# Audio tower: DCT, two-way state-space scan, experts, windowed attention, sparse head

A Trainium2 kernel in raw Bass, and a series of changes to it. Each change is traced through the code, then its result is given.

The kernel takes `NB` inputs through three stages: a DCT with a two-direction state-space layer in six chunks, then eight experts and windowed attention, then a sparse output head. Each engine has its own instruction stream. In those of PE, ACT, DVE and Pool, `merged` interleaves three Python generators by an order string, so that stage 1 of one input runs beside stage 2 of the previous input and stage 3 of the one before that. SBUF buffers such as `xs`, `lg` and `h2` are allocated once and reused for every input, and PSUM holds the matmul results. SP moves inputs, outputs and the decay rows by DMA. After setup, order between engines comes only from the semaphores in `G`, which rise by a fixed number per input, listed in `COUNTS`.

## The inputs

The reference program's inputs, by name, type and shape:

~~~text
x: float32 [32, 80000]
L0_attn_fwd_Win: float32 [548, 128]
L0_attn_fwd_convw: float32 [288, 4]
L0_attn_fwd_convb: float32 [288]
L0_attn_fwd_dtbias: float32 [4]
L0_attn_fwd_Alog: float32 [4]
L0_attn_fwd_D: float32 [4]
L0_attn_fwd_normw: float32 [256]
L0_attn_fwd_Wout: float32 [128, 256]
L0_attn_bwd_Win: float32 [548, 128]
L0_attn_bwd_convw: float32 [288, 4]
L0_attn_bwd_convb: float32 [288]
L0_attn_bwd_dtbias: float32 [4]
L0_attn_bwd_Alog: float32 [4]
L0_attn_bwd_D: float32 [4]
L0_attn_bwd_normw: float32 [256]
L0_attn_bwd_Wout: float32 [128, 256]
L0_attn_proj_W: float32 [128, 256]
L0_attn_proj_b: float32 [128]
L0_attn_ln_g: float32 [128]
L0_attn_ln_b: float32 [128]
L0_ffn_gate_w: float32 [128, 8]
L0_ffn_gate_b: float32 [8]
L0_ffn_w1: float32 [8, 128, 512]
L0_ffn_b1: float32 [8, 512]
L0_ffn_w2: float32 [8, 512, 128]
L0_ffn_b2: float32 [8, 128]
L1_attn_Wq: float32 [128, 128]
L1_attn_Wk: float32 [128, 128]
L1_attn_bk: float32 [128]
L1_attn_Wv: float32 [128, 128]
L1_attn_pos: float32 [16, 8]
L1_ffn_input_patterns: float32 [512, 128]
L1_ffn_process_input_weights: float32 [256, 512]
L1_ffn_process_values: float32 [256, 64]
L1_ffn_output_input_weights: float32 [512, 64]
L1_ffn_output_patterns: float32 [512, 128]
~~~

## The kernel

This version passes the check below. Parts that the changes do not touch are left out, as marked.

~~~python
from contextlib import ExitStack
import numpy as np
import concourse.bass as bass
from concourse import mybir
ALU = mybir.AluOpType
ACT = mybir.ActivationFunctionType
F32 = mybir.dt.float32
U32 = mybir.dt.uint32
AX = mybir.AxisListType
P = 128
HOP = 128
L = 626
REAL = 625
TILES = 5
W = TILES * P
NS = 16
NH = 4
HD = 64
CH = 6
Q = 105
S = CH * Q
WIN = NS + Q
SC = Q + 1
SE = SC + NS
RING = 4
PAD = 20
UW = PAD + W + 4
TAPS = 4
BC = 48
CW = 2 * P + BC
E = 8
BATCHES = E * TILES // 4
KB = 4
AW = 8
TAIL = AW - 1
NI, NP_, NO = 512, 256, 512
K1, K2, K3 = 64, 128, 64
EPS = 1e-5
GONE = -3.0e38
HQ = S // 2
HALF_UNITS = 20
DA_UNIT = 8
DA_AT = 352
LAYOUT = [
# ... lines 45 to 52 left out
SETUP = [("wconv", 2 * CW), ("convw", 2 * TAPS * CW), ("wout", 4 * P), ("projT", 2 * P)]
AT, COLS, SETUP_COLS = {}, 0, 0
# ... lines 55 to 60 left out
COUNTS = dict(
    x_in=32, xT_ps=1, xT_sb=1, h_ps=1, h_sb=1, var1=3, rstd1=3, u_done=1, uT_ps=1, u_sb=1,
    dt_ps=1, dt_arg=3, dt_act=3, dA_ps=1, dA_sb=1, dA_out=16, ab0=48, ab1=48, ab2=48, ab3=48, proj_ps=HALF_UNITS, proj_sb=HALF_UNITS,
    scanned=12, mix_ps=12, m_done=12, y_ps=12, y_tmp=12, y_gated=2, pad_zero=1, y_sq=2,
    o_ps=1, ub=1, r_norm=1, attn_scaled=2, h1_done=1,
    var2=3, rstd2=3, u2_done=1, u2T_ps=1, u2T_sb=1, gate_ps=1, gate_arg=1, gate_exp=1,
    gate_done=1, gT_ps=1, gT_sb=1, b2_ps=1, acc_done=BATCHES + 1, hid_ps=2 * E * KB, hid_sb=2 * E * KB, exp_ps=BATCHES,
    u3_done=1, u3T_ps=1, u3T_sb=1, qkv_ps=6, qkv_sb=6, lg_max=1, lg_done=1, lg_exp=1, den_tree=2, den_done=1, weighted=1, val_tree=4, att_done=1,
    attT_ps=1, h3_done=1, u4_done=1, u4T_ps=1, u4T_sb=1,
    h3_kept=1, a1_ps=5, a1_sb=5, sel1=5, s1T_ps=5, s1T_sb=5, a2_ps=5, a2_sb=5, top2=5, e2=5, sel2=5,
    wT_ps=5, wT_sb=5, agg_ps=5, agg_sb=5, a3_ps=5, a3_sb=5, sel3=5, oT_ps=5, oT_sb=5, fin_ps=5, out_sb=5, out_dma=32,
)
PE_ORDER = ("33333322112222222222223223223222231221232322222322332222231211122222222222222222222221313232232322223232"
            "22312223232133111131111231112212212311221111111111111111111111111111113111111111111111111111111131111111"
            "11113321313132333")
ACT_ORDER = ("33332323121222222222222222222223222232232222221322223223222222222212323222232222222322233232322222222222"
             "22222222222222222223322322232232322222232223222223222222223221311311111133111113111211113112222221111111"
             "11111111111113213111111111131113323")
DVE_ORDER = ("32333232332331333233333332313312333333323332333233333333333321333332333132322333311231331331131111111113"
             "1112131111213232332333131333")
POOL_ORDER = ("321132222222221121111")
def merged(order, *stages):
    for digit in order:
        stage = stages[int(digit) - 1]
        if stage is not None:
            next(stage, None)
def last_expert(i):
    return (4 * i + 3) // TILES
class Signal:
    def __init__(self, sem, per):
        self.s, self.per = sem, per
    def __call__(self, b, k):
        return b * self.per + (k + 1)
def audio_tower(nc, NB, consts_d, setup_d, x_d, out_d, rows_d):
    ctx = ExitStack()
    with ctx:
        def sb(name, shape, dt=F32):
            return ctx.enter_context(nc.sbuf_tensor(name, shape, dt))
        def ps(name, n):
            return ctx.enter_context(nc.psum_tensor(name, [P, n], F32))
        G = {n: Signal(ctx.enter_context(nc.semaphore(n)), c) for n, c in COUNTS.items()}
        weights_in = ctx.enter_context(nc.semaphore("weights_in"))
        setup_done = ctx.enter_context(nc.semaphore("setup_done"))
        fused_ps = ctx.enter_context(nc.semaphore("fused_ps"))
        link1, link2, link3 = (ctx.enter_context(nc.semaphore(f"link{i + 1}")) for i in range(3))
        alog_held = ctx.enter_context(nc.semaphore("alog_held"))
        a_exp = ctx.enter_context(nc.semaphore("a_exp"))
        pool_setup = ctx.enter_context(nc.semaphore("pool_setup"))
        cst = sb("cst", [P, COLS])
        hid = sb("hid", [P, 2, KB, W])
        def c(name, rows=P):
            at, n = AT[name]
            return cst[0:rows, at:at + n]
        def staged(name):
            at, n = AT[name]
            return hid[:].rearrange("p a j w -> p (a j w)")[:, at:at + n]
        ident = c("ident")
        wconv = sb("wconv_s", [P, 2, TAPS, CW])
        nega = c("alog")
        fused = sb("fused", [P, 4, P])
        skip = sb("skip", [P, 4, P])
        zero1 = sb("zero1", [P, 1, 1])
        tick = sb("tick", [P, 1])
        tick_pool = sb("tick_pool", [P, 1])
        mhalf = sb("mhalf", [P, 10])
        x_sb = sb("x_sb", [P, TILES, P])
        h = sb("h", [P, TILES, P])
        stats = [sb(f"stats{i}", [P, TILES, 6]) for i in range(2)]
        mv = [sb(f"mv{i}", [P, TILES, 2]) for i in range(2)]
        nmean = [sb(f"nmean{i}", [P, TILES]) for i in range(2)]
        vare = [sb(f"vare{i}", [P, 10]) for i in range(2)]
        rstd = [sb(f"rstd{i}", [P, 10]) for i in range(2)]
        u = sb("u", [P, TILES, P])
        xT = u[:].rearrange("p t d -> p (t d)")
        ub = sb("ub_t", [P, TILES, P])
        u_fm = sb("u_fm", [P, 2, UW])
        dtw = sb("dtw", [WIN, 5, 2 * CH * NH])
        dts = sb("dts", [WIN, 2 * CH, NH])
        dtA_wide = sb("dtA", [WIN, P])
        dtA = dtA_wide[:, 0:2 * CH * NH]
        dAT = sb("dAT", [2 * CH * NH, SE])
        ab = [sb(f"ab{i}", [WIN, NH, SE]) for i in range(RING)]
        xs4 = sb("xs", [P, 2, 2, CH * WIN + NS])[:]
        xs_all = xs4[:, :, :, 0:CH * WIN].rearrange("p d g (c t) -> p d g c t", c=CH)
        zs4 = sb("zs", [P, 2, 2, W])[:]
        xs, zs, ysq = [xs4[:, d] for d in range(2)], [zs4[:, d, :, 0:S] for d in range(2)], [zs4[:, d] for d in range(2)]
        Bw = [sb(f"Bw{d}", [NS, CH, P]) for d in range(2)]
        Cs = [sb(f"Cs{d}", [NS, CH, WIN]) for d in range(2)]
        Mt = [sb(f"Mt{d}", [WIN, NH, WIN]) for d in range(2)]
        Xw = [sb(f"Xw{d}", [WIN, NH, HD]) for d in range(2)]
        yg = sb("yg", [P, 4, W])
        h2 = sb("h2", [P, TILES, P])
        un = sb("un", [P, TILES, P])
        uT = sb("uT", [P, W])
        lgt = sb("lgt", [P, 6, TILES, E])
        top8 = sb("top8", [P, TILES, E])
# ... lines 157 to 179 left out
        def tok(t):
            return slice(t * P, (t + 1) * P)
        def tap(d, i, lo, n):
            at = PAD + lo + i - (TAPS - 1)
            return u_fm[:, d, at:at + n]
        def step_window(d, ch):
            at = PAD + ch * Q - NS
            return u_fm[:, d, at:at + WIN]
        def weights_of(d, unit):
            if unit < 3:
                lo, n = ((2 * P, BC), (0, P), (P, P))[unit]
                return [(wconv[:, d, i, lo:lo + n], i) for i in range(TAPS)]
            z = c("wz").rearrange("p (d g n) -> p d g n", d=2, g=2)
            return [(z[:, d, unit - 3, :], TAPS - 1)]
        block = ctx.enter_context(nc.Block())
        @block.sync
        def _(sp):
# ... lines 197 to 199 left out
            for lo, hi in zip(cuts, cuts[1:]):
                sp.dma_start(cst[:, lo:hi], consts_d[:, lo:hi]).then_inc(weights_in, 16)
            sp.dma_start(hid[:].rearrange("p a j w -> p (a j w)")[:, 0:SETUP_COLS], setup_d[:, :]).then_inc(weights_in, 16)
            sp.wait_ge(pool_setup, 1)
            def load(b):
                sp.wait_ge(G["xT_ps"].s, G["xT_ps"](b, 0))
                xb = x_d[bass.ds(b, 1), :, :]
                sp.dma_start(x_sb[:, 0:4, :], xb[:, 0:4 * P, :].rearrange("o (t p) d -> p (o t) d", p=P)).then_inc(G["x_in"].s, 16)
                sp.dma_start(x_sb[0:REAL - 4 * P, 4, :], xb[:, 4 * P:REAL, :].rearrange("o p d -> p (o d)")).then_inc(G["x_in"].s, 16)
            def store(b):
                sp.wait_ge(G["out_sb"].s, G["out_sb"](b, TILES))
                o = out_d[bass.ds(b, 1), :, :]
                sp.dma_start(o[:, 0:4 * P, :].rearrange("o (t p) d -> p (o t) d", p=P), hk[:, 0:4, :]).then_inc(G["out_dma"].s, 16)
                sp.dma_start(o[:, 4 * P:L, :].rearrange("o p d -> p (o d)"), hk[0:L - 4 * P, 4, :]).then_inc(G["out_dma"].s, 16)
            def spread_decays(b):
                sp.wait_ge(G["dA_sb"].s, G["dA_sb"](b, 1))
                sp.wait_ge(G["scanned"].s, G["scanned"](b, 0))
                sp.dma_start(rows_d.rearrange("k (h t) -> (k h) t", h=NH), dAT[:]).then_inc(G["dA_out"].s, 16)
                sp.wait_ge(G["dA_out"].s, G["dA_out"](b, 16))
                for k in range(2 * CH):
                    ch, d = divmod(k, 2)
                    at = d * CH + ch
                    sp.wait_ge(G["m_done"].s, G["m_done"](b, max(k + 1 - RING, 0)))
                    sp.dma_start(ab[k % RING][:].rearrange("p h t -> p (h t)"),
                                 rows_d[at:at + 1, :].broadcast_to((WIN, NH * SE))).then_inc(G[f"ab{k % RING}"].s, 16)
            for b in range(3):
                load(b)
                spread_decays(b)
            with sp.Fori(3, NB) as b:
                load(b)
                store(b - 3)
                spread_decays(b)
            for b in range(NB - 3, NB):
                store(b)
            sp.wait_ge(G["out_dma"].s, NB * 32 + 1)
        def first(b):
            return isinstance(b, int) and b == 0
        def run(engine, order, stage1, stage2, stage3):
            merged(order, stage1(engine, 0), None, None)
            merged(order, stage1(engine, 1), stage2(engine, 0), None)
            with engine.Fori(2, NB) as b:
                merged(order, stage1(engine, b), stage2(engine, b - 1), stage3(engine, b - 2))
            merged(order, None, stage2(engine, NB - 1), stage3(engine, NB - 2))
            merged(order, None, None, stage3(engine, NB - 1))
        def normalized(pool, i, k, b, dst, src):
            var, rs = G[f"var{i + 1}"], G[f"rstd{i + 1}"]
            pool.wait_ge(var.s, var(b, k))
            nc.gpsimd.tensor_tensor(rstd[i][:, 0:TILES], vare[i][:, 0:TILES], mhalf[:, 0:TILES], ALU.pow).then_inc(rs.s, 1)
            pool.wait_ge(rs.s, rs(b, k))
            nc.gpsimd.tensor_tensor(tick_pool[:], zero1[:, 0, :], zero1[:, 0, :], ALU.add)
            for t in range(TILES):
                last = nc.gpsimd.tensor_scalar(dst[:, t, :], src[:, t, :], nmean[i][:, t:t + 1], rstd[i][:, t:t + 1], ALU.add, ALU.mult)
            return last
        def pool_stage1(pool, b):
# ... lines 254 to 256 left out
            pool.wait_ge(G["r_norm"].s, G["r_norm"](b, 0))
            nc.gpsimd.tensor_tensor(ub[:], u[:], c("projb").unsqueeze(1).broadcast_to((P, TILES, P)), ALU.add).then_inc(G["ub"].s, 1)
            yield
            for d in range(2):
# ... lines 261 to 264 left out
                pool.wait_ge(G["y_tmp"].s, G["y_tmp"](b, 11 + d))
                pool.wait_ge(G["proj_sb"].s, G["proj_sb"](b, HALF_UNITS))
                for g in range(2):
                    for c0, c1, n in ((0, CH - 1, Q), (CH - 1, CH, L - (CH - 1) * Q)):
                        dst = yg[:, 2 * d + g, :] if d == 0 else yg[:, 2 * d + g, L - 1::-1]
                        last = nc.gpsimd.tensor_tensor(dst[:, c0 * Q:c0 * Q + (c1 - c0) * n].rearrange("p (c t) -> p c t", t=n),
                                                       xs_all[:, d, g, c0:c1, NS:NS + n],
                                                       zs[d][:, g, c0 * Q:c0 * Q + (c1 - c0) * n].rearrange("p (c t) -> p c t", t=n), ALU.mult)
                last.then_inc(G["y_gated"].s, 1)
            nc.gpsimd.memset(xs_all.rearrange("p d g c t -> p (d g) c t")[:, :, :, 0:NS], 0.0)
            nc.gpsimd.memset(xs4[:, :, :, CH * WIN:], 0.0).then_inc(G["pad_zero"].s, 1)
            yield
            pool.wait_ge(G["var1"].s, G["var1"](b, 2))
            nc.gpsimd.tensor_tensor(rstd[0][:], vare[0][:], mhalf[:], ALU.pow).then_inc(G["rstd1"].s, 1)
            yield
            normalized(pool, 0, 3, b, u, ub).then_inc(G["r_norm"].s, 1)
            pool.wait_ge(G["r_norm"].s, G["r_norm"](b, 1))
            nc.gpsimd.tensor_tensor(u[:], u[:], c("lng").unsqueeze(1).broadcast_to((P, TILES, P)), ALU.mult).then_inc(G["attn_scaled"].s, 1)
            yield
            pool.wait_ge(G["attn_scaled"].s, G["attn_scaled"](b, 1))
            nc.gpsimd.tensor_tensor(u[:], u[:], c("lnb").unsqueeze(1).broadcast_to((P, TILES, P)), ALU.add).then_inc(G["attn_scaled"].s, 1)
            yield
            pool.wait_ge(G["attn_scaled"].s, G["attn_scaled"](b, 2))
            nc.gpsimd.tensor_tensor(h[:], h[:], u[:], ALU.add).then_inc(G["h1_done"].s, 1)
        def pool_stage2(pool, b):
            pool.wait_ge(G["u4T_ps"].s, G["u4T_ps"](b, 0))
            normalized(pool, 1, 1, b, un, h).then_inc(G["u2_done"].s, 1)
            yield
            normalized(pool, 1, 2, b, un, h2).then_inc(G["u3_done"].s, 1)
            yield
            pool.wait_ge(G["lg_max"].s, G["lg_max"](b, 1))
            for w in range(AW):
                last = nc.gpsimd.tensor_tensor(lg[:, w, :], lg[:, w, :], red[:, 0, :], ALU.subtract)
            last.then_inc(G["lg_done"].s, 1)
            yield
            pool.wait_ge(G["lg_exp"].s, G["lg_exp"](b, 1))
            for w in range(4):
                last = nc.gpsimd.tensor_tensor(red[:, w, :], lg[:, w, :], lg[:, w + 4, :], ALU.add)
            last.then_inc(G["den_tree"].s, 1)
            yield
            pool.wait_ge(G["den_tree"].s, G["den_tree"](b, 1))
            for w in range(2):
                last = nc.gpsimd.tensor_tensor(red[:, w, :], red[:, w, :], red[:, w + 2, :], ALU.add)
            last.then_inc(G["den_tree"].s, 1)
            yield
            pool.wait_ge(G["den_tree"].s, G["den_tree"](b, 2))
            nc.gpsimd.tensor_tensor(red[:, 0, :], red[:, 0, :], red[:, 1, :], ALU.add).then_inc(G["den_done"].s, 1)
            yield
            pool.wait_ge(G["den_done"].s, G["den_done"](b, 1))
            for w in range(AW // 2, AW):
                last = nc.gpsimd.tensor_tensor(lg[:, w, :], lg[:, w, :], v[:, w:w + W], ALU.mult)
            last.then_inc(G["val_tree"].s, 1)
            for j, n in enumerate((4, 2, 1)):
                yield
                if j == 0:
                    pool.wait_ge(G["weighted"].s, G["weighted"](b, 1))
                pool.wait_ge(G["val_tree"].s, G["val_tree"](b, j + 1))
                for w in range(n):
                    last = nc.gpsimd.tensor_tensor(lg[:, w, :], lg[:, w, :], lg[:, w + n, :], ALU.add)
                last.then_inc(G["val_tree"].s, 1)
            yield
            normalized(pool, 1, 3, b, un, h2).then_inc(G["u4_done"].s, 1)
        def pool_stage3(pool, b):
            pool.wait_ge(G["h3_done"].s, G["h3_done"](b, 1))
            pool.wait_ge(G["out_dma"].s, G["out_dma"](b, 0))
            nc.gpsimd.tensor_tensor(hk[:], h2[:], zero1[:].broadcast_to((P, TILES, P)), ALU.add).then_inc(G["h3_kept"].s, 1)
            yield
        @block.gpsimd
        def _(pool):
            nc.gpsimd.memset(x_sb[:, 4, :], 0.0)
            nc.gpsimd.memset(u_fm[:], 0.0)
            nc.gpsimd.memset(zero1[:], 0.0)
            nc.gpsimd.memset(mhalf[:], -0.5)
            nc.gpsimd.memset(dtA_wide[:], 0.0)
            for d in range(2):
                nc.gpsimd.memset(Bw[d][:, :, WIN:P], 0.0)
            nc.gpsimd.memset(dAT[:, 0:1], 0.0)
            nc.gpsimd.memset(dAT[:, SC:SE], 1.0)
            nc.gpsimd.memset(xs4, 0.0)
            nc.gpsimd.memset(yg[:, :, L:W], 0.0)
            nc.gpsimd.memset(q[:, W:], 0.0)
            nc.gpsimd.memset(v[:, W:], 0.0).then_inc(pool_setup, 1)
            run(pool, POOL_ORDER, pool_stage1, pool_stage2, pool_stage3)
        def pe_stage1(pe, b):
            pe.wait_ge(G["x_in"].s, G["x_in"](b, 32))
            pe.wait_ge(G["r_norm"].s, G["r_norm"](b, 0))
            for t in range(TILES):
                last = nc.tensor.transpose(pS[:, tok(t)], x_sb[:, t, :], ident)
            last.then_inc(G["xT_ps"].s, 1)
            yield
            pe.wait_ge(G["xT_sb"].s, G["xT_sb"](b, 1))
            for t in range(TILES):
                last = nc.tensor.matmul(pS[:, tok(t)], xT[:, tok(t)], c("dct"), start=True, stop=True)
            last.then_inc(G["h_ps"].s, 1)
            yield
# ... lines 360 to 371 left out
            for n in range(HALF_UNITS):
# ... lines 373 to 379 left out
                if n == DA_UNIT:
                    pe.wait_ge(G["dt_act"].s, G["dt_act"](b, 3))
                    at = 512 * (n % 3) + DA_AT
                    nc.tensor.transpose(pS[:, at:at + WIN], dtA_wide[:], ident[0:WIN, 0:WIN]).then_inc(G["dA_ps"].s, 1)
                blocks = weights_of(d, unit)
                rows = BC if unit == 0 else P
                for j, (wt, i) in enumerate(blocks):
                    last = nc.tensor.matmul(pS[0:rows, 512 * (n % 3):512 * (n % 3) + HQ], wt, tap(d, i, half * HQ, HQ),
                                            start=(j == 0), stop=(j == len(blocks) - 1))
                last.then_inc(G["proj_ps"].s, 1)
            def mix(k):
                ch, d = divmod(k, 2)
                at = B1 * (k % 2)
                yield
                if k >= 2:
                    pe.wait_ge(G["m_done"].s, G["m_done"](b, k - 1))
                nc.tensor.matmul(pS[:, at:at + WIN], Bw[d][:, ch, :], Cs[d][:, ch, :], start=True, stop=True)
                yield
                if k >= 2:
                    pe.wait_ge(G["y_tmp"].s, G["y_tmp"](b, k - 1))
                elif k == 0:
                    pe.wait_ge(G["pad_zero"].s, G["pad_zero"](b, 0))
                for g in range(2):
                    last = nc.tensor.transpose(pS[:, at + P + g * P:at + P + (g + 1) * P], xs[d][:, g, ch * WIN:ch * WIN + P], ident)
                last.then_inc(G["mix_ps"].s, 1)
            def combine(k):
                ch, d = divmod(k, 2)
                yield
                if k:
                    pe.wait_ge(G["y_tmp"].s, G["y_tmp"](b, k))
                for g in range(2):
                    nc.tensor.matmul(pS[:, B2 + g * WIN:B2 + (g + 1) * WIN], skip[:, 2 * d + g, :], xs[d][:, g, NS + ch * WIN:NS + (ch + 1) * WIN],
                                     start=(g == 0), stop=False)
                yield
                pe.wait_ge(G["m_done"].s, G["m_done"](b, k + 1))
                for hh in range(NH):
                    g, r = divmod(hh, 2)
                    last = nc.tensor.matmul(pS[r * HD:(r + 1) * HD, B2 + g * WIN:B2 + (g + 1) * WIN], Xw[d][:, hh, :], Mt[d][:, hh, :],
                                            start=False, stop=(g == 1))
                last.then_inc(G["y_ps"].s, 1)
# ... lines 420 to 444 left out
        def pe_stage2(pe, b):
# ... lines 446 to 468 left out
            def up(n):
                e, j = divmod(n // 2, KB)
                yield
                if n == 0:
                    pe.wait_ge(G["acc_done"].s, G["acc_done"](b, 1))
                if n >= 2:
                    pe.wait_ge(G["hid_sb"].s, G["hid_sb"](b, n - 1))
                lo = W // 2 * (n % 2)
                nc.tensor.matmul(pM[:, 512 * (n % 2):512 * (n % 2) + W // 2], w1[:, e, j * P:(j + 1) * P], uT[:, lo:lo + W // 2],
                                 start=True, stop=True).then_inc(G["hid_ps"].s, 1)
            def down(i):
                yield
                pe.wait_ge(G["acc_done"].s, G["acc_done"](b, i + 1))
                pe.wait_ge(G["hid_sb"].s, G["hid_sb"](b, 8 * (last_expert(i) + 1)))
                for m in range(4 * i, 4 * i + 4):
                    e, t = divmod(m, TILES)
                    for j in range(KB):
                        last = nc.tensor.matmul(pM[:, B2 + P * (m % 4):B2 + P * (m % 4 + 1)], hid[:, e % 2, j, tok(t)], w2[:, e, j, :],
                                                start=(j == 0), stop=(j == KB - 1))
                last.then_inc(G["exp_ps"].s, 1)
# ... lines 489 to 503 left out
            for n in range(6):
# ... lines 505 to 508 left out
                nc.tensor.matmul(pM[:, 512 * (n % 3):512 * (n % 3) + W // 2], c(("wq", "wk", "wv")[n // 2]), uT[:, lo:lo + W // 2],
                                 start=True, stop=True).then_inc(G["qkv_ps"].s, 1)
            yield
            pe.wait_ge(G["att_done"].s, G["att_done"](b, 1))
# ... lines 513 to 520 left out
        def pe_stage3(pe, b):
            pe.wait_ge(G["u4T_sb"].s, G["u4T_sb"](b, 1))
            pe.wait_ge(G["out_sb"].s, G["out_sb"](b, 0))
            for t in range(TILES):
# ... lines 525 to 527 left out
                at = 512 * (t % 2)
                nc.tensor.matmul(pD[:, at:at + NI], u4T[:, tok(t)], c("ipT"), start=True, stop=True).then_inc(G["a1_ps"].s, 1)
            for t in range(TILES):
                yield
# ... lines 532 to 545 left out
            for t in range(TILES):
# ... lines 547 to 562 left out
                pe.wait_ge(G["agg_sb"].s, G["agg_sb"](b, t + 1))
                nc.tensor.matmul(pD[:, 0:NO], aggT[:], c("owT", HD), start=True, stop=True).then_inc(G["a3_ps"].s, 1)
            for t in range(TILES):
                yield
# ... lines 567 to 581 left out
        def _(pe):
            pe.wait_ge(weights_in, 80)
            pe.wait_ge(pool_setup, 1)
            wo = staged("wout").rearrange("p (k i) -> p k i", k=4)
            pj = staged("projT").rearrange("p (d m) -> p d m", d=2)
            for k in range(4):
                last = nc.tensor.matmul(pS[:, k * P:(k + 1) * P], wo[:, k, :], pj[:, k // 2, :], start=True, stop=True)
            last.then_inc(fused_ps, 1)
            pe.wait_ge(setup_done, 1)
            run(pe, PE_ORDER, pe_stage1, pe_stage2, pe_stage3)
        def act_stage1(act, b):
            act.wait_ge(G["xT_ps"].s, G["xT_ps"](b, 1))
            act.wait_ge(G["h1_done"].s, G["h1_done"](b, 0))
            nc.scalar.copy(xT, pS[:, 0:W]).then_inc(G["xT_sb"].s, 1)
            yield
            act.wait_ge(G["h_ps"].s, G["h_ps"](b, 1))
            if not first(b):
                act.wait_ge(G["acc_done"].s, G["acc_done"](b - 1, 1))
            nc.scalar.copy(h[:].rearrange("p t d -> p (t d)"), pS[:, 0:W]).then_inc(G["h_sb"].s, 1)
            yield
            act.wait_ge(G["uT_ps"].s, G["uT_ps"](b, 1))
            nc.scalar.copy(u_fm[:, 0, PAD:PAD + W], pS[:, 0:W])
            nc.scalar.copy(u_fm[:, 1, PAD + L - 1:PAD + L - 1 - W:-1], pS[:, 0:W]).then_inc(G["u_sb"].s, 1)
            yield
            act.preload_act_table_set("natural_log_exp_and_others")
# ... lines 607 to 615 left out
            for n in range(HALF_UNITS):
# ... lines 617 to 622 left out
                if n == DA_UNIT:
                    at = 512 * (n % 3) + DA_AT
                    nc.scalar.copy(dAT[:, 1:SC], pS[0:2 * CH * NH, at + NS:at + WIN]).then_inc(G["dA_sb"].s, 1)
                if unit == 0:
                    nc.scalar.activation(Bw[d][:, half * CH // 2:(half + 1) * CH // 2, NS:WIN], px[0:NS].rearrange("p (c t) -> p c t", c=CH // 2),
# ... lines 628 to 636 left out
            for k in range(2 * CH):
                yield
                ch, d = divmod(k, 2)
                act.wait_ge(G["y_ps"].s, G["y_ps"](b, k + 1))
                nc.scalar.copy(xs[d][:, :, NS + ch * WIN:NS + (ch + 1) * WIN], pS[:, B2:B2 + 2 * WIN].rearrange("p (g t) -> p g t", g=2)).then_inc(G["y_tmp"].s, 1)
            yield
            for d in range(2):
# ... lines 644 to 646 left out
        def act_stage2(act, b):
# ... lines 648 to 669 left out
            for n in range(6):
# ... lines 671 to 676 left out
                else:
                    nc.scalar.copy((q, None, v)[n // 2][:, lo:lo + W // 2], px).then_inc(G["qkv_sb"].s, 1)
            yield
            act.wait_ge(G["lg_done"].s, G["lg_done"](b, 1))
            nc.scalar.activation(lg, lg, ACT.Exp).then_inc(G["lg_exp"].s, 1)
            yield
            act.wait_ge(G["u4T_ps"].s, G["u4T_ps"](b, 1))
            nc.scalar.copy(u4T[:], pM[:, 0:W]).then_inc(G["u4T_sb"].s, 1)
        def act_stage3(act, b):
            for t in range(TILES):
                yield
                act.wait_ge(G["a1_ps"].s, G["a1_ps"](b, t + 1))
                at = 512 * (t % 2)
                nc.scalar.activation(a1[:, t, :], pD[:, at:at + NI], ACT.Gelu).then_inc(G["a1_sb"].s, 1)
            for t in range(TILES):
                yield
# ... lines 693 to 717 left out
        def _(act):
            act.wait_ge(weights_in, 80)
            act.wait_ge(pool_setup, 1)
            act.wait_ge(alog_held, 1)
            nc.scalar.activation(nega[:], nega[:], ACT.Exp).then_inc(a_exp, 1)
            for d in range(2):
                for ch in range(CH):
                    nc.scalar.copy(Bw[d][:, ch, 0:NS], ident[0:NS, 0:NS])
                    last = nc.scalar.copy(Cs[d][:, ch, Q:WIN], ident[0:NS, 0:NS])
            last.then_inc(a_exp, 1)
            run(act, ACT_ORDER, act_stage1, act_stage2, act_stage3)
        def linker(dve, sem):
            n = [0]
            def link(ins, lag=0):
                n[0] += 1
                ins.then_inc(sem, 1)
                if n[0] > lag:
                    dve.wait_ge(sem, n[0] - lag)
            return link
        def moments(link, i, src, var):
            for t in range(TILES):
                last = nc.vector.bn_stats(stats[i][:, t, :], src[:, t, :])
            link(last)
            for t in range(TILES):
                last = nc.vector.bn_aggr(mv[i][:, t, :], stats[i][:, t, :])
            link(last)
            nc.vector.tensor_scalar(nmean[i][:], mv[i][:, :, 0], -1.0, None, ALU.mult)
            nc.vector.tensor_scalar(vare[i][:, 0:TILES], mv[i][:, :, 1], EPS, None, ALU.add).then_inc(var.s, 1)
        def dve_stage1(dve, b):
            link = linker(dve, link1)
# ... lines 748 to 751 left out
            ND = 2 * CH * NH
# ... lines 753 to 755 left out
            dve.wait_ge(G["dt_act"].s, G["dt_act"](b, 1))
            nc.vector.tensor_scalar(dtw[:, 2, :], dtw[:, 1, :], 1.0, None, ALU.add).then_inc(G["dt_arg"].s, 1)
            yield
            dve.wait_ge(G["dt_arg"].s, G["dt_arg"](b, 2))
# ... lines 760 to 770 left out
            def scan(k):
                yield
                arrived = G[f"ab{k % RING}"]
                dve.wait_ge(arrived.s, arrived(b, 16 * (k // RING + 1)))
                decays = ab[k % RING][:].rearrange("p h t -> p (h t)")
                nc.vector.tensor_tensor_scan(decays, decays, c("scan_src", WIN), 0.0, ALU.mult, ALU.add).then_inc(G["scanned"].s, 1)
            def weigh(k):
                ch, d = divmod(k, 2)
                at = B1 * (k % 2)
                yield
                dve.wait_ge(G["mix_ps"].s, G["mix_ps"](b, k + 1))
                nc.vector.tensor_tensor(Xw[d][:], pS[0:WIN, at + P:at + 3 * P].rearrange("p (h e) -> p h e", h=NH),
                                        dts[:, d * CH + ch, :].unsqueeze(2).broadcast_to((WIN, NH, HD)), ALU.mult)
                dve.wait_ge(G["scanned"].s, G["scanned"](b, k + 1))
                nc.vector.tensor_tensor(Mt[d][:], ab[k % RING][:, :, 1:SE],
                                        pS[0:WIN, at:at + WIN].unsqueeze(1).broadcast_to((WIN, NH, WIN)), ALU.mult).then_inc(G["m_done"].s, 1)
            yield from scan(0)
            for k in range(2 * CH):
# ... lines 789 to 792 left out
            dve.wait_ge(G["o_ps"].s, G["o_ps"](b, 1))
            nc.vector.tensor_scalar(vare[0][:], pS[:, 2 * W:2 * W + 10], EPS, None, ALU.add).then_inc(G["var1"].s, 1)
            yield
            dve.wait_ge(G["ub"].s, G["ub"](b, 1))
# ... lines 797 to 804 left out
        def dve_stage2(dve, b):
# ... lines 806 to 814 left out
            link(nc.vector.tensor_reduce(sm5[:, 0, :], lgt[:, 0], AX.X, ALU.max))
            nc.vector.tensor_tensor(lgt[:, 1], lgt[:, 0], sm5[:, 0, :].unsqueeze(2).broadcast_to(wide), ALU.subtract).then_inc(G["gate_arg"].s, 1)
            yield
            dve.wait_ge(G["gate_exp"].s, G["gate_exp"](b, 1))
# ... lines 819 to 828 left out
            for j in range(2):
                link(nc.vector.tensor_tensor(lgt[:, 4 + j], c("iota8").unsqueeze(1).broadcast_to(wide),
                                             lgt[:, 3, :, j:j + 1].broadcast_to(wide), ALU.is_equal))
                link(nc.vector.tensor_tensor(lgt[:, 4 + j], lgt[:, 4 + j], top8[:, :, j:j + 1].broadcast_to(wide), ALU.mult))
            nc.vector.tensor_tensor(gate[:], lgt[:, 4], lgt[:, 5], ALU.add).then_inc(G["gate_done"].s, 1)
            yield
            dve.wait_ge(G["b2_ps"].s, G["b2_ps"](b, 1))
            dve.wait_ge(G["h3_kept"].s, G["h3_kept"](b, 0))
            nc.vector.tensor_tensor(h2[:].rearrange("p t d -> p (t d)"), h[:].rearrange("p t d -> p (t d)"), pM[:, 0:W],
                                    ALU.add).then_inc(G["acc_done"].s, 1)
            for i in range(BATCHES):
                yield
# ... lines 841 to 858 left out
            link(nc.vector.tensor_tensor(red[:, 0:2, :], red[:, 0:2, :], red[:, 2:4, :], ALU.max))
            nc.vector.tensor_tensor(red[:, 0, :], red[:, 0, :], red[:, 1, :], ALU.max).then_inc(G["lg_max"].s, 1)
            yield
            dve.wait_ge(G["den_tree"].s, G["den_tree"](b, 1))
            for w in range(AW // 2):
                last = nc.vector.tensor_tensor(lg[:, w, :], lg[:, w, :], v[:, w:w + W], ALU.mult)
# ... lines 865 to 868 left out
            yield
            dve.wait_ge(G["val_tree"].s, G["val_tree"](b, 4))
            nc.vector.tensor_tensor(att[:], lg[:, 0, :], red[:, 1, :], ALU.mult).then_inc(G["att_done"].s, 1)
            yield
            dve.wait_ge(G["attT_ps"].s, G["attT_ps"](b, 1))
            nc.vector.tensor_tensor(h2[:].rearrange("p t d -> p (t d)"), h2[:].rearrange("p t d -> p (t d)"), pM[:, 0:W],
                                    ALU.add).then_inc(G["h3_done"].s, 1)
            yield
            dve.wait_ge(G["h3_done"].s, G["h3_done"](b, 1))
            moments(link, 1, h2, G["var2"])
            dve.sem_clear(link2)
        def dve_stage3(dve, b):
            link = linker(dve, link3)
            def places(spare):
                return [work[:, 0, :], work[:, 1, :], a2[:, spare:spare + 2, :].rearrange("p t n -> p (t n)")]
            def take_top(tiles, src, k, work, firsts=None):
                nc.vector.memset(tick[:], 0.0)
                for r in range(k // 8):
# ... lines 887 to 894 left out
                    if r == 0 and firsts is not None:
                        lo, hi = tiles[0], tiles[-1] + 1
                        nc.vector.tensor_scalar(nmax[:, lo:hi], firsts[:, lo:hi, 0], -1.0, None, ALU.mult).then_inc(G["top2"].s, len(tiles))
            def select(tiles, work, done):
                for i, t in enumerate(tiles):
                    nc.vector.scalar_tensor_tensor(a1[:, t, :], work[i], GONE, a1[:, t, :], ALU.is_equal, ALU.mult).then_inc(done.s, 1)
                    if i == 0:
                        link(nc.vector.memset(tick[:], 0.0))
                yield
                dve.wait_ge(done.s, done(b, tiles[-1] + 1))
            def out(t):
                yield
                dve.wait_ge(G["fin_ps"].s, G["fin_ps"](b, t + 1))
                nc.vector.tensor_tensor(hk[:, t, :], hk[:, t, :], pD[:, 512:512 + P], ALU.add).then_inc(G["out_sb"].s, 1)
            groups = [range(0, 3), range(3, TILES)]
            for tiles in groups:
# ... lines 911 to 942 left out
        def _(dve):
            dve.wait_ge(weights_in, 80)
            nc.vector.tensor_scalar(nega[:], c("alog"), 88.5, None, ALU.min).then_inc(alog_held, 1)
            wb = staged("wconv").rearrange("p (d n) -> p d n", d=2).unsqueeze(2).broadcast_to((P, 2, TAPS, CW))
            for d in range(2):
                nc.vector.tensor_tensor(wconv[:, d], wb[:, d], staged("convw").rearrange("p (d i n) -> p d i n", d=2, i=TAPS)[:, d], ALU.mult)
            dve.wait_ge(a_exp, 2)
            nc.vector.tensor_scalar(nega[:], nega[:], -1.0, None, ALU.mult)
            for k in range(4):
                nc.vector.tensor_scalar(skip[:, k, :], ident, c("dskip")[:, k:k + 1], None, ALU.mult)
            dve.wait_ge(fused_ps, 1)
            for k in range(4):
                last = nc.vector.tensor_scalar(fused[:, k, :], pS[:, k * P:(k + 1) * P], c("normw")[:, k:k + 1], None, ALU.mult)
            last.then_inc(setup_done, 1)
            dve.wait_ge(setup_done, 1)
            run(dve, DVE_ORDER, dve_stage1, dve_stage2, dve_stage3)
def constants():
    k = np.arange(HOP)[:, None].astype(np.float64)
    t = np.arange(HOP)[None, :].astype(np.float64)
    D = np.cos(np.pi * (2.0 * t + 1.0) * k / (2.0 * HOP))
    scale = np.full((HOP, 1), np.sqrt(2.0 / HOP))
    scale[0, 0] = np.sqrt(1.0 / HOP)
    dct = (scale * D).astype(np.float32).T
    src = np.zeros((WIN, NH, SE), np.float32)
    src[:NS, :, 0] = 1.0
    for j in range(NS, WIN):
        src[j, :, j - NS + 1] = 1.0
    live = np.zeros((WIN, 2), np.float32)
    live[NS:, 0], live[:NS, 1] = 1.0, 1.0
    tail = np.zeros((P, AW, TAIL), np.float32)
    for w in range(AW):
        tail[:, w, TAIL - w:] = GONE
    return dict(ident=np.eye(P, dtype=np.float32), dct=dct, scan_src=src, live=live, mean256=np.full((P, 1), 1 / 256, np.float32),
                iota8=np.tile(np.arange(E, dtype=np.float32), (P, 1)), tail=tail)
def laid_out(a):
# ... lines 978 to 983 left out
    o["dtb"] = rows(np.concatenate([np.tile(a[f"L0_attn_{d}_dtbias"], CH) for d in dirs]))
    o["alog"] = rows(np.concatenate([np.tile(a[f"L0_attn_{d}_Alog"], CH) for d in dirs]))
    o["wdt"] = np.concatenate([x[544:548].T for x in w], 1)
    o["wz"] = np.concatenate([x[0:256].T for x in w], 1)
    def bc(x):
        gap = np.zeros(x.shape[:-1] + (NS,), x.dtype)
        return np.concatenate([x[..., 0:272], gap, x[..., 272:288]], -1)
# ... lines 991 to 1008 left out
    o["pos"] = np.tile(a["L1_attn_pos"], (8, 1))
# ... lines 1010 to 1017 left out
def packed(parts, layout, cols):
    out = np.zeros((P, cols), np.float32)
    for name, n in layout:
        at = AT[name][0]
        v = parts[name]
        v = v.reshape(v.shape[0], -1)
        out[0:v.shape[0], at:at + n] = v
    return out
def kernel(**inputs):
# ... lines 1027 to 1029 left out
    NB = a["x"].shape[0]
    nc = bacc.Bacc("TRN2", target_bir_lowering=False, num_devices=1, dynamic_dma_scratch_size=8192)
    parts = {**constants(), **laid_out(a)}
    consts, setup = packed(parts, LAYOUT, COLS), packed(parts, SETUP, SETUP_COLS)
    x = np.ascontiguousarray(a["x"]).reshape(NB, REAL, HOP)
    cd = nc.dram_tensor("in_weights", consts.shape, F32, kind="ExternalInput").ap()
    sd = nc.dram_tensor("in_setup", setup.shape, F32, kind="ExternalInput").ap()
    xd = nc.dram_tensor("in_x", x.shape, F32, kind="ExternalInput").ap()
    od = nc.dram_tensor("out", (NB, L, P), F32, kind="ExternalOutput").ap()
    rd = nc.dram_tensor("decay_rows", (2 * CH, NH * SE), F32, kind="Internal").ap()
    audio_tower(nc, NB, cd, sd, xd, od, rd)
    r = run_bass_kernel_spmd(nc, [{"in_weights": consts, "in_setup": setup, "in_x": x}], core_ids=[0])
    return r.results[0]["out"]
~~~

## The check

Each version is built for the chip and then run in the instruction-level simulator with its race detector on. The run must end, and the outputs must be finite and agree with the reference within bounds. A version can fail by a data race (a PSUM bank conflict among them), a semaphore race, a deadlock, NaN or inf, wrong values, a read of memory that it has not written, or a refusal by the build. The simulator fills memory that was never written with NaN and refuses most reads of bytes that still belong to an earlier tile.

## Change 1, to the kernel above

~~~diff
--- before.py
+++ after.py
@@ -319,9 +319,7 @@
                 if j == 0:
                     pool.wait_ge(G["weighted"].s, G["weighted"](b, 1))
                 pool.wait_ge(G["val_tree"].s, G["val_tree"](b, j + 1))
-                for w in range(n):
-                    last = nc.gpsimd.tensor_tensor(lg[:, w, :], lg[:, w, :], lg[:, w + n, :], ALU.add)
-                last.then_inc(G["val_tree"].s, 1)
+                nc.gpsimd.tensor_tensor(lg[:, 0:n, :], lg[:, 0:n, :], lg[:, n:2 * n, :], ALU.add).then_inc(G["val_tree"].s, 1)
             yield
             normalized(pool, 1, 3, b, un, h2).then_inc(G["u4_done"].s, 1)
         def pool_stage3(pool, b):
~~~

The change replaces the loop of per-row additions in each `val_tree` step of `pool_stage2` with one Pool addition over `lg[:, 0:n, :]` and `lg[:, n:2 * n, :]`. Two things are to be checked: whether the rows that each merged addition writes are disjoint from the rows `lg[:, n:2 * n, :]` it reads, and whether `val_tree` still rises once per step, only after all the step's rows are written.

The loop `for j, n in enumerate((4, 2, 1))` gives three additions. With n = 4 the instruction writes rows 0 to 3 and reads rows 4 to 7; with n = 2 it writes 0 and 1 and reads 2 and 3; with n = 1 it writes 0 and reads 1. The other source is the output range itself, element for element. Within a step no row is both a result and a row of `lg[:, n:2 * n, :]`, and 2n never exceeds `AW` = 8, so the sums are those of the row loop.

The row loop raised `val_tree` on its last instruction only, and the merged addition raises it once. With the step that weights rows 4 to 7, that makes four increments per input, which is `val_tree=4`. The waits `(b, j + 1)` stand at 4b+2, 4b+3 and 4b+4, and the Vector engine's `(b, 4)` at 4b+5, one apart. The Trainium skill's GPSIMD page has an instruction complete only when all eight cores have read and written, so each increment follows all n rows. The `weighted` wait still precedes the first addition.

Verdict: it passes the check.

Result: the version passed the check.

## Change 2, to the kernel above

~~~diff
--- before.py
+++ after.py
@@ -140,11 +140,12 @@
         dtA = dtA_wide[:, 0:2 * CH * NH]
         dAT = sb("dAT", [2 * CH * NH, SE])
         ab = [sb(f"ab{i}", [WIN, NH, SE]) for i in range(RING)]
-        xs4 = sb("xs", [P, 2, 2, CH * WIN + NS])[:]
-        xs_all = xs4[:, :, :, 0:CH * WIN].rearrange("p d g (c t) -> p d g c t", c=CH)
+        xs_all = sb("xs", [P, 2, 2, CH + 1, WIN])
+        xs4 = xs_all[:].rearrange("p d g c t -> p d g (c t)")
+        states = xs_all[:].rearrange("p d g c t -> p (d g) c t")[:, :, :, 0:NS]
         zs4 = sb("zs", [P, 2, 2, W])[:]
         xs, zs, ysq = [xs4[:, d] for d in range(2)], [zs4[:, d, :, 0:S] for d in range(2)], [zs4[:, d] for d in range(2)]
-        Bw = [sb(f"Bw{d}", [NS, CH, P]) for d in range(2)]
+        Bw = [sb(f"Bw{d}", [NS, CH, WIN]) for d in range(2)]
         Cs = [sb(f"Cs{d}", [NS, CH, WIN]) for d in range(2)]
         Mt = [sb(f"Mt{d}", [WIN, NH, WIN]) for d in range(2)]
         Xw = [sb(f"Xw{d}", [WIN, NH, HD]) for d in range(2)]
@@ -293,19 +294,13 @@
             normalized(pool, 1, 2, b, un, h2).then_inc(G["u3_done"].s, 1)
             yield
             pool.wait_ge(G["lg_max"].s, G["lg_max"](b, 1))
-            for w in range(AW):
-                last = nc.gpsimd.tensor_tensor(lg[:, w, :], lg[:, w, :], red[:, 0, :], ALU.subtract)
-            last.then_inc(G["lg_done"].s, 1)
+            nc.gpsimd.tensor_tensor(lg, lg, red[:, 0:1, :].broadcast_to((P, AW, W)), ALU.subtract).then_inc(G["lg_done"].s, 1)
             yield
             pool.wait_ge(G["lg_exp"].s, G["lg_exp"](b, 1))
-            for w in range(4):
-                last = nc.gpsimd.tensor_tensor(red[:, w, :], lg[:, w, :], lg[:, w + 4, :], ALU.add)
-            last.then_inc(G["den_tree"].s, 1)
+            nc.gpsimd.tensor_tensor(red, lg[:, 0:4, :], lg[:, 4:8, :], ALU.add).then_inc(G["den_tree"].s, 1)
             yield
             pool.wait_ge(G["den_tree"].s, G["den_tree"](b, 1))
-            for w in range(2):
-                last = nc.gpsimd.tensor_tensor(red[:, w, :], red[:, w, :], red[:, w + 2, :], ALU.add)
-            last.then_inc(G["den_tree"].s, 1)
+            nc.gpsimd.tensor_tensor(red[:, 0:2, :], red[:, 0:2, :], red[:, 2:4, :], ALU.add).then_inc(G["den_tree"].s, 1)
             yield
             pool.wait_ge(G["den_tree"].s, G["den_tree"](b, 2))
             nc.gpsimd.tensor_tensor(red[:, 0, :], red[:, 0, :], red[:, 1, :], ALU.add).then_inc(G["den_done"].s, 1)
@@ -336,11 +331,9 @@
             nc.gpsimd.memset(zero1[:], 0.0)
             nc.gpsimd.memset(mhalf[:], -0.5)
             nc.gpsimd.memset(dtA_wide[:], 0.0)
-            for d in range(2):
-                nc.gpsimd.memset(Bw[d][:, :, WIN:P], 0.0)
             nc.gpsimd.memset(dAT[:, 0:1], 0.0)
             nc.gpsimd.memset(dAT[:, SC:SE], 1.0)
-            nc.gpsimd.memset(xs4, 0.0)
+            nc.gpsimd.memset(states, 0.0)
             nc.gpsimd.memset(yg[:, :, L:W], 0.0)
             nc.gpsimd.memset(q[:, W:], 0.0)
             nc.gpsimd.memset(v[:, W:], 0.0).then_inc(pool_setup, 1)
@@ -393,14 +386,14 @@
                 yield
                 if k >= 2:
                     pe.wait_ge(G["m_done"].s, G["m_done"](b, k - 1))
-                nc.tensor.matmul(pS[:, at:at + WIN], Bw[d][:, ch, :], Cs[d][:, ch, :], start=True, stop=True)
+                nc.tensor.matmul(pS[0:WIN, at:at + WIN], Bw[d][:, ch, :], Cs[d][:, ch, :], start=True, stop=True)
                 yield
                 if k >= 2:
                     pe.wait_ge(G["y_tmp"].s, G["y_tmp"](b, k - 1))
                 elif k == 0:
                     pe.wait_ge(G["pad_zero"].s, G["pad_zero"](b, 0))
                 for g in range(2):
-                    last = nc.tensor.transpose(pS[:, at + P + g * P:at + P + (g + 1) * P], xs[d][:, g, ch * WIN:ch * WIN + P], ident)
+                    last = nc.tensor.transpose(pS[0:WIN, at + P + g * P:at + P + (g + 1) * P], xs[d][:, g, ch * WIN:(ch + 1) * WIN], ident)
                 last.then_inc(G["mix_ps"].s, 1)
             def combine(k):
                 ch, d = divmod(k, 2)
~~~

The change gives `xs` a seventh slot, clears only `states` at setup, narrows `Bw` and the `mix` outputs to `WIN`, and merges Pool loops over `lg` and `red`. Two things are to be checked: whether every column of `xs` that `mix` and `combine` read is written first, and whether the two `pad_zero` memsets kept in `pool_stage1` write disjoint or ordered bytes under the new layout.

`mix` transposes columns `ch * WIN` to `(ch + 1) * WIN`, which end at 725, and `combine` starts `NS` later and ends at 741. The state columns are the first 16 of each slot. `nc.gpsimd.memset(states, 0.0)` covers them in all seven slots, 726 to 741 included, ahead of `pool_setup`, for which PE waits. The smaller setup clear misses no state column.

`pool_stage1` keeps its two clears. In the kernel `xs_all` viewed six slots, columns 0 to 725, and `xs4[:, :, :, CH * WIN:]` was columns 726 to 741. Now `xs_all` has `CH + 1` = 7 slots, so the first clear also writes 726 to 741, while the second writes the whole last slot, 726 to 846. They share 16 columns in each of four direction and group pairs, on every partition.

Only the second carries an increment, `pad_zero`, and no wait stands between them. The GPSIMD page of the Trainium skill says that consecutive Pool instructions are no barrier between the Q7 cores, and the race detector takes two Pool writes of the same bytes with no wait between them as unordered: a data race. On a chip the same core would write the same zeros twice, without harm.

Verdict: it fails with a data race.

Result: the version failed with a data race.

~~~text
RaceCondition: Single-core race (core 0)
WRITE(xs) without proper synchronization with prior op WRITE(xs) which is Pool instruction #33, but this WRITE is only synchronized with Pool instructions through #23.
Prior Instruction I-382 :  PL Memset out=[dt.float32@xs_set:[[3388, 128], [121, 28], [1, 16]]] mode=Const constant=0 
Current Instruction I-383 :  PL Memset out=[dt.float32@xs_set+726:[[3388, 128], [847, 4], [1, 121]]] mode=Const constant=0  update:S[pad_zero]++1
~~~

## Change 3, on top of change 1

~~~diff
--- before.py
+++ after.py
@@ -70,15 +70,15 @@
     h3_kept=1, a1_ps=5, a1_sb=5, sel1=5, s1T_ps=5, s1T_sb=5, a2_ps=5, a2_sb=5, top2=5, e2=5, sel2=5,
     wT_ps=5, wT_sb=5, agg_ps=5, agg_sb=5, a3_ps=5, a3_sb=5, sel3=5, oT_ps=5, oT_sb=5, fin_ps=5, out_sb=5, out_dma=32,
 )
-PE_ORDER = ("33333322112222222222223223223222231221232322222322332222231211122222222222222222222221313232232322223232"
-            "22312223232133111131111231112212212311221111111111111111111111111111113111111111111111111111111131111111"
-            "11113321313132333")
-ACT_ORDER = ("33332323121222222222222222222223222232232222221322223223222222222212323222232222222322233232322222222222"
-             "22222222222222222223322322232232322222232223222223222222223221311311111133111113111211113112222221111111"
-             "11111111111113213111111111131113323")
-DVE_ORDER = ("32333232332331333233333332313312333333323332333233333333333321333332333132322333311231331331131111111113"
-             "1112131111213232332333131333")
-POOL_ORDER = ("321132222222221121111")
+PE_ORDER = ("13333322321222222222222323223223222232322222222322222222233232222222222222222223222222222222222323233333"
+            "31232322222213111333111111111111111111111111111111111111131111111111111111111111111111111113111111111111"
+            "11311331311233233")
+ACT_ORDER = ("33331222222232322122222222222222322322232222232223222232222222222222222222222322222222233333332222222222"
+             "22222222222222222222222222222222233322222222222222223333333313232222223331311111111211111111111111111111"
+             "11111111111111111111311111311131332")
+DVE_ORDER = ("23332323323333332333323333323332333233333323333333323333233333233123233333321311133333323132311111111111"
+             "1211111113111133333331221333")
+POOL_ORDER = ("332112222222221112111")
 def merged(order, *stages):
     for digit in order:
         stage = stages[int(digit) - 1]
@@ -140,11 +140,12 @@
         dtA = dtA_wide[:, 0:2 * CH * NH]
         dAT = sb("dAT", [2 * CH * NH, SE])
         ab = [sb(f"ab{i}", [WIN, NH, SE]) for i in range(RING)]
-        xs4 = sb("xs", [P, 2, 2, CH * WIN + NS])[:]
-        xs_all = xs4[:, :, :, 0:CH * WIN].rearrange("p d g (c t) -> p d g c t", c=CH)
+        xs_all = sb("xs", [P, 2, 2, CH + 1, WIN])
+        xs4 = xs_all[:].rearrange("p d g c t -> p d g (c t)")
+        states = xs_all[:].rearrange("p d g c t -> p (d g) c t")[:, :, :, 0:NS]
         zs4 = sb("zs", [P, 2, 2, W])[:]
         xs, zs, ysq = [xs4[:, d] for d in range(2)], [zs4[:, d, :, 0:S] for d in range(2)], [zs4[:, d] for d in range(2)]
-        Bw = [sb(f"Bw{d}", [NS, CH, P]) for d in range(2)]
+        Bw = [sb(f"Bw{d}", [NS, CH, WIN]) for d in range(2)]
         Cs = [sb(f"Cs{d}", [NS, CH, WIN]) for d in range(2)]
         Mt = [sb(f"Mt{d}", [WIN, NH, WIN]) for d in range(2)]
         Xw = [sb(f"Xw{d}", [WIN, NH, HD]) for d in range(2)]
@@ -271,8 +272,7 @@
                                                        xs_all[:, d, g, c0:c1, NS:NS + n],
                                                        zs[d][:, g, c0 * Q:c0 * Q + (c1 - c0) * n].rearrange("p (c t) -> p c t", t=n), ALU.mult)
                 last.then_inc(G["y_gated"].s, 1)
-            nc.gpsimd.memset(xs_all.rearrange("p d g c t -> p (d g) c t")[:, :, :, 0:NS], 0.0)
-            nc.gpsimd.memset(xs4[:, :, :, CH * WIN:], 0.0).then_inc(G["pad_zero"].s, 1)
+            nc.gpsimd.memset(states, 0.0).then_inc(G["pad_zero"].s, 1)
             yield
             pool.wait_ge(G["var1"].s, G["var1"](b, 2))
             nc.gpsimd.tensor_tensor(rstd[0][:], vare[0][:], mhalf[:], ALU.pow).then_inc(G["rstd1"].s, 1)
@@ -293,19 +293,13 @@
             normalized(pool, 1, 2, b, un, h2).then_inc(G["u3_done"].s, 1)
             yield
             pool.wait_ge(G["lg_max"].s, G["lg_max"](b, 1))
-            for w in range(AW):
-                last = nc.gpsimd.tensor_tensor(lg[:, w, :], lg[:, w, :], red[:, 0, :], ALU.subtract)
-            last.then_inc(G["lg_done"].s, 1)
+            nc.gpsimd.tensor_tensor(lg, lg, red[:, 0:1, :].broadcast_to((P, AW, W)), ALU.subtract).then_inc(G["lg_done"].s, 1)
             yield
             pool.wait_ge(G["lg_exp"].s, G["lg_exp"](b, 1))
-            for w in range(4):
-                last = nc.gpsimd.tensor_tensor(red[:, w, :], lg[:, w, :], lg[:, w + 4, :], ALU.add)
-            last.then_inc(G["den_tree"].s, 1)
+            nc.gpsimd.tensor_tensor(red, lg[:, 0:4, :], lg[:, 4:8, :], ALU.add).then_inc(G["den_tree"].s, 1)
             yield
             pool.wait_ge(G["den_tree"].s, G["den_tree"](b, 1))
-            for w in range(2):
-                last = nc.gpsimd.tensor_tensor(red[:, w, :], red[:, w, :], red[:, w + 2, :], ALU.add)
-            last.then_inc(G["den_tree"].s, 1)
+            nc.gpsimd.tensor_tensor(red[:, 0:2, :], red[:, 0:2, :], red[:, 2:4, :], ALU.add).then_inc(G["den_tree"].s, 1)
             yield
             pool.wait_ge(G["den_tree"].s, G["den_tree"](b, 2))
             nc.gpsimd.tensor_tensor(red[:, 0, :], red[:, 0, :], red[:, 1, :], ALU.add).then_inc(G["den_done"].s, 1)
@@ -334,11 +328,9 @@
             nc.gpsimd.memset(zero1[:], 0.0)
             nc.gpsimd.memset(mhalf[:], -0.5)
             nc.gpsimd.memset(dtA_wide[:], 0.0)
-            for d in range(2):
-                nc.gpsimd.memset(Bw[d][:, :, WIN:P], 0.0)
             nc.gpsimd.memset(dAT[:, 0:1], 0.0)
             nc.gpsimd.memset(dAT[:, SC:SE], 1.0)
-            nc.gpsimd.memset(xs4, 0.0)
+            nc.gpsimd.memset(states, 0.0)
             nc.gpsimd.memset(yg[:, :, L:W], 0.0)
             nc.gpsimd.memset(q[:, W:], 0.0)
             nc.gpsimd.memset(v[:, W:], 0.0).then_inc(pool_setup, 1)
@@ -391,14 +383,14 @@
                 yield
                 if k >= 2:
                     pe.wait_ge(G["m_done"].s, G["m_done"](b, k - 1))
-                nc.tensor.matmul(pS[:, at:at + WIN], Bw[d][:, ch, :], Cs[d][:, ch, :], start=True, stop=True)
+                nc.tensor.matmul(pS[0:WIN, at:at + WIN], Bw[d][:, ch, :], Cs[d][:, ch, :], start=True, stop=True)
                 yield
                 if k >= 2:
                     pe.wait_ge(G["y_tmp"].s, G["y_tmp"](b, k - 1))
                 elif k == 0:
                     pe.wait_ge(G["pad_zero"].s, G["pad_zero"](b, 0))
                 for g in range(2):
-                    last = nc.tensor.transpose(pS[:, at + P + g * P:at + P + (g + 1) * P], xs[d][:, g, ch * WIN:ch * WIN + P], ident)
+                    last = nc.tensor.transpose(pS[0:WIN, at + P + g * P:at + P + (g + 1) * P], xs[d][:, g, ch * Q:ch * Q + WIN], ident)
                 last.then_inc(G["mix_ps"].s, 1)
             def combine(k):
                 ch, d = divmod(k, 2)
~~~

The change rewrites the four order strings, merges Pool loops over `lg` and `red`, gives `xs` a seventh slot, clears only `states`, and narrows `Bw` and the `mix` outputs to `WIN`. Two things are to be checked: whether the new orders let every engine's waits be met, and whether columns `ch * Q` to `ch * Q + WIN`, which `mix` transposes, are chunk `ch`'s window in `xs`.

`POOL_ORDER` holds eight 1s, eleven 2s and two 3s in both forms, so Pool's generators lose no turn. A string moves the point at which an instruction is issued; it changes no operand and no value that a wait names. Which columns `mix` reads is the same under any order.

In `xs`, chunk `ch` starts at `ch * WIN` = 121·ch: 16 state columns, then `Q` = 105 inputs. `act_stage1` stores y at `NS + ch * WIN`, so its last 16 columns become the next slot's state, and `combine` reads at the same stride. The transpose starts at `ch * Q` = 105·ch, which is 16·ch columns too low. Only chunk 0 agrees.

For chunk 1 it takes columns 105 to 225. Rows 0 to 15 receive chunk 0's last outputs in place of the state at 121 to 136, the state lands in rows 16 to 31, and inputs 226 to 241 are lost. At chunk 5 the shift is 80. `weigh` multiplies these rows by `dts` of the true positions, so five chunks in each direction give wrong values.

Verdict: it gives wrong values.

Result: the version gave wrong values.

~~~text
output 0 (32, 626, 128): relative error 2.405e-01 (under 2e-2 is asked for); farthest at (29, 284, 56): -39.51341247558594 for 32.812660217285156
~~~
